# A change to a kernel

A Trainium2 kernel in raw Bass. Each change is traced through the code before it is run; then its result is given, and at the end why.

## The inputs

From the reference program:

~~~python
kernel_name = 'mk_decoder_postln_d1_seqx_r4_6172a6'
~~~

The reference program's inputs, by name, type and shape:

~~~text
x: float32 [1, 2048, 256]
ctx_1024: float32 [1, 1601, 256]
L0_attn_u: float32 [256, 16]
L0_attn_v: float32 [256, 16]
L0_attn_decay_logit: float32 [16]
L0_attn_alpha_logit: float32 [16]
L0_attn_k_base_gate_logit: float32 []
L0_attn_k_base_kernel: float32 [4]
L0_attn_proj_w: float32 [256, 256]
L0_attn_proj_b: float32 [256]
L0_attn_norm1_w: float32 [256]
L0_attn_norm2_w: float32 [256]
L0_attn_mlp_w1: float32 [256, 1024]
L0_attn_mlp_b1: float32 [1024]
L0_attn_mlp_w2: float32 [1024, 256]
L0_attn_mlp_b2: float32 [256]
L0_xattn_Wq: float32 [256, 256]
L0_xattn_Wk: float32 [256, 256]
L0_xattn_Wv: float32 [256, 256]
L0_xattn_gru_wi: float32 [768, 256]
L0_xattn_gru_wh: float32 [768, 256]
L0_xattn_gru_bi: float32 [768]
L0_xattn_gru_bh: float32 [768]
L0_xattn_slot_norm_w: float32 [256]
L0_xattn_input_norm_w: float32 [256]
L0_ffn_router_w: float32 [256, 8]
L0_ffn_router_b: float32 [8]
L0_ffn_expert_bias: float32 [8]
L0_ffn_w1: float32 [8, 256, 1024]
L0_ffn_b1: float32 [8, 1024]
L0_ffn_w2: float32 [8, 1024, 256]
L0_ffn_b2: float32 [8, 256]
~~~

## The kernel

This version passes the check below. Parts that the changes do not touch are left out, as marked.

~~~python
import math
from contextlib import ExitStack
import concourse.bass as bass
from concourse import mybir
F32 = mybir.dt.float32
F32R = mybir.dt.float32r
I32 = mybir.dt.int32
BF16 = mybir.dt.bfloat16
ALU = mybir.AluOpType
ACT = mybir.ActivationFunctionType
AX_X = mybir.AxisListType.X
P = 128
T = 2048
D = 256
DH = D // P
NT = T // P
CH = 512
NC = T // CH
TPC = CH // P
R = 16
# ... lines 21 to 24 left out
FT = F // P
# ... lines 26 to 28 left out
ITERS = 3
NE = 8
# ... lines 31 to 35 left out
def bc(ap, axis, n):
    return ap.unsqueeze(axis).broadcast_to([*ap.shape[:axis], n, *ap.shape[axis:]])
class Chain:
    def __init__(self, eng, sem, base=0):
        self.eng, self.sem, self.n, self.base = eng, sem, 0, base
# ... lines 41 to 44 left out
    def mark(self, ins):
        self.n += 1
        ins.then_inc(self.sem, 1)
        return self.base + self.n
# ... lines 49 to 68 left out
def head(nc, io, shared, psum, dest, at, first):
    ident, ones, sT = shared["ident"], shared["ones"], shared["sT"]
    xT = sT
    kq_hi, kq_lo, v_hi, v_lo = (dest[n] for n in ("kq_hi", "kq_lo", "v_hi", "v_lo"))
    wi_hi, wi_lo, wh_hi, wh_lo, rs16, bias = (dest[n] for n in ("wi_hi", "wi_lo", "wh_hi", "wh_lo", "rs16", "bias"))
    G = 3 * D
    LAST = NC - 1
    W = 2 * R + D
    NS = R + KTAP
    bank = [psum[:, i] for i in range(8)]
    place = [at["loose"]]
    def sb(name, shape, dt=F32, at=None):
# ... lines 81 to 86 left out
    def sem(name):
        shared["head_sems"].append(nc.alloc_semaphore("h_" + name))
        return shared["head_sems"][-1]
# ... lines 90 to 114 left out
    S = sb("S", [P, TPC + 1, D])
# ... lines 116 to 125 left out
    lg = sb("lg", [P, R + 1])
# ... lines 127 to 138 left out
    assert place[0] <= first["rout_w_at"], place[0]
    ss1, rs1, t1, ss2, rs2, t2, ssL, rsL, tL, nbL = (thin[:, i] for i in range(10))
    w1_hi = nc.alloc_sbuf_tensor_at("h_w1_hi", [P, DH, F], F32R, offset=at["s_hi"])
    w1_lo = nc.alloc_sbuf_tensor_at("h_w1_lo", [P, DH, F], F32R, offset=at["s_hi"] + 4 * DH * F)
    w2_hi = nc.alloc_sbuf_tensor_at("h_w2_hi", [P, FT, D], F32R, offset=at["s_lo"])
    w2_lo = nc.alloc_sbuf_tensor_at("h_w2_lo", [P, FT, D], F32R, offset=at["s_lo"] + 4 * FT * D)
    cxT = nc.alloc_sbuf_tensor_at("h_cxT", [P, DH, M], F32, offset=at["acc"])
    cx = nc.alloc_sbuf_tensor_at("h_cx", [P, MT, D], F32, offset=at["v_lo"])
# ... lines 147 to 154 stand in the diff
        sem(n) for n in ("sq_ok", "rs1_ok", "pj_mm", "pj_sb", "cats", "cat_mm", "turned", "A_mm", "A_sb", "S_mm", "S_sb", "o_mm", "h2_sb"))
    rs2_ok, n2_ok, hT_mm, hT_hi_ok, hT_lo_ok, w_hi_ok, w_lo_ok = (
        sem(n) for n in ("rs2_ok", "n2_ok", "hT_mm", "hT_hi_ok", "hT_lo_ok", "w_hi_ok", "w_lo_ok"))
    up_mm, gelu_ok, g_hi_ok, g_lo_ok, down_mm, res_ok, z_ok, ln_ok, x1_ok, x1_mm, x1_sb = (
# ... lines 159 to 164 stand in the diff
    def tok(c, j):
        return slice((c * TPC + j) * P, (c * TPC + j + 1) * P)
    def chunk(c):
        return slice(c * CH, (c + 1) * CH)
    KEYS = -(-M // CH)
    pieces = ([("wkq", h, 0, D) for h in range(DH)]
              + [("kq", h, c * CH, min(CH, M - c * CH)) for c in range(KEYS) for h in range(DH)]
              + [("wi", h, n0, min(CH, G - n0)) for n0 in range(0, G, CH) for h in range(DH)])
# ... lines 173 to 200 left out
    with block_ctx as block:
        @block.sync
# ... lines 203 to 209 stand in the diff
            load_x(0)
            sp.dma_start(pw[:, :, 0:R], io["u"].rearrange("(c p) r -> p c r", p=P)).then_inc(ld_pw, 16)
            sp.dma_start(pw[:, :, R:2 * R], io["v"].rearrange("(c p) r -> p c r", p=P)).then_inc(ld_pw, 16)
            sp.dma_start(pw[:, :, 2 * R:], io["projT"].rearrange("(c p) f -> p c f", p=P)).then_inc(ld_pw, 16)
            sp.dma_start(w1_32[:], io["mlp_w1"].rearrange("(c p) f -> p c f", p=P)).then_inc(ld_w1, 16)
            for t, name in ((wq, "Wq"), (wk, "Wk")):
                sp.dma_start(t[:], io[name].rearrange("(c p) f -> p c f", p=P)).then_inc(ld_k, 16)
            sp.dma_start(xcols[:], io["x_cols"]).then_inc(ld_k, 16)
            sp.dma_start(w2_32[:], io["mlp_w2"].rearrange("(c p) f -> p c f", p=P)).then_inc(ld_w2, 16)
            sp.dma_start(b2[:], io["mlp_b2"].partition_broadcast(P)).then_inc(ld_w2, 16)
            load_x(1)
            sp.dma_start(cxT[:], io["ctxT"].rearrange("(c p) t -> p c t", p=P)).then_inc(ld_cT, 16)
            load_x(2)
            sp.dma_start(first["rout_w"][:], io["router_w"].rearrange("(c p) e -> p c e", p=P)).then_inc(first["ld_rout"], 16)
            sp.dma_start(first["rout_b"][:, 0], io["router_b"].partition_broadcast(P)).then_inc(first["ld_rout"], 16)
            sp.dma_start(first["rout_b"][:, 1], io["expert_bias"].partition_broadcast(P)).then_inc(first["ld_rout"], 16)
            sp.wait_ge(pc_mm, BEFORE)
            sp.dma_start(wv[:], io["Wv"].rearrange("(c p) f -> p c f", p=P)).then_inc(ld_g, 16)
            sp.dma_start(wiT[:], io["gru_wiT"].rearrange("(c p) f -> p c f", p=P)).then_inc(ld_g, 16)
            sp.dma_start(whT[:], io["gru_whT"].rearrange("(c p) f -> p c f", p=P)).then_inc(ld_g, 16)
            sp.dma_start(bi[:], io["gru_cols"]).then_inc(ld_g, 16)
            sp.wait_ge(zeroed, 2)
# ... lines 232 to 249 stand in the diff
            g.step(pool.memset(taps[:], 0.0))
            g.step(pool.memset(later[:], 1.0))
# ... lines 252 to 273 left out
            pool.memset(ones[:], 1.0).then_inc(consts, 1)
# ... lines 275 to 284 left out
            pool.wait_ge(ld_w2, 32)
            for c in range(NC):
# ... lines 287 to 289 left out
                pool.tensor_tensor(x[:, c % 3], x[:, c % 3], bc(b2[:], 1, TPC), ALU.add).then_inc(res_ok, 1)
# ... lines 291 to 296 left out
        def _(act):
# ... lines 298 to 354 left out
            def apply(c):
                act.wait_ge(ln_ok, c + 1)
                for j in range(TPC):
                    act.activation(x[:, c % 3, j], x[:, c % 3, j], ACT.Identity, bias=nbL[:, j:j + 1], scale=rsL[:, j:j + 1]).then_inc(x1_ok, 1)
# ... lines 359 to 455 left out
        def _(v):
# ... lines 457 to 490 left out
            def states(c):
                rows = slice(64, 64 + NS)
# ... lines 493 to 528 left out
            def sums(c):
                v.wait_ge(down_mm, (c + 1) * FT)
                v.wait_ge(res_ok, c + 1)
                for i in range(DH):
                    v.tensor_tensor(x[:, c % 3, 2 * i:2 * i + 2], bank[6 + i].rearrange("p (t d) -> p t d", d=D),
                                    x[:, c % 3, 2 * i:2 * i + 2], ALU.add).then_inc(z_ok, 1)
            def moments(c):
                v.wait_ge(z_ok, DH * (c + 1))
                if c >= 1:
                    v.wait_ge(x1_ok, c * TPC)
                for j in range(TPC):
                    k.mark(v.bn_stats(stats[:, j], x[:, c % 3, j]))
                v.wait_ge(vchain, k.base + k.n)
                for j in range(TPC):
                    k.mark(v.bn_aggr(mv[:, j], stats[:, j]))
                v.wait_ge(vchain, k.base + k.n)
                k.step(v.tensor_scalar(ssL, mv[:, :, 1], EPS_LN, None, ALU.add))
                rsqrt_begin(v, k, rsL, ssL, tL)
# ... lines 547 to 549 left out
            def piece_lo(i):
# ... lines 551 to 557 left out
                    v.scalar_tensor_tensor(out=kq_lo[:, h, n0:n0 + n], in0=piece_source(i), scalar=xcols[:, DH + h:DH + h + 1],
                                           in1=kq_hi[:, h, n0:n0 + n].bitcast(F32), op0=ALU.mult, op1=ALU.subtract).then_inc(pc_ok, 1)
                else:
# ... lines 561 to 571 stand in the diff
                v.wait_ge(v_hi_ok, g + 1)
                k.mark(v.tensor_tensor(v_lo[:, VG[g]], cx[:, VG[g]], v_hi[:, VG[g]].bitcast(F32), ALU.subtract))
            v.memset(sg[:], 0.0).then_inc(zeroed, 1)
            v.memset(cx[:, MT - 1], 0.0).then_inc(zeroed, 1)
            v.memset(S[:], 0.0).then_inc(zeroed, 1)
# ... lines 577 to 579 left out
            k.step(v.tensor_scalar(lg[:, 0:R], sg[:, 0:R], 0.15, 1.0, ALU.max, ALU.min))
            v.tensor_scalar(lg[:, R:], sg[:, 2 * R:2 * R + 1], 0.15, 1.0, ALU.max, ALU.min).then_inc(expos, 1)
            v.wait_ge(ld_pw, 16 * 5)
# ... lines 583 to 589 left out
            v.tensor_tensor(qw[:], bc(expf[:, 1], 2, R), bc(lg[:, 0:R], 1, NSUB + 1), ALU.mult).then_inc(coef_ok, 1)
# ... lines 591 to 599 left out
            v.tensor_tensor(coef[:], coef[:], lg[:, R:], ALU.mult).then_inc(coef_ok, 1)
# ... lines 601 to 604 left out
            v.wait_ge(ld_k, 48)
# ... lines 606 to 622 left out
            for c in range(NC):
# ... lines 624 to 656 left out
                moments(c)
                if a < NC:
                    for i in range(*BORDER[c]):
                        piece_lo(i)
                    factors(c)
# ... lines 662 to 668 stand in the diff
                    piece_lo(BORDER[c][0] + 1)
                    first["rms"](v, k, 0, c - 1)
# ... lines 671 to 673 left out
                    v.wait_ge(ld_g, 64)
                    k.mark(v.tensor_tensor(bias[:, 0:2 * DH], bi[:, 0:2 * DH], bi[:, 3 * DH:5 * DH], ALU.add))
                    k.mark(v.tensor_copy(bias[:, 2 * DH:3 * DH], bi[:, 2 * DH:3 * DH]))
                    k.mark(v.tensor_copy(bias[:, 3 * DH:], bi[:, 5 * DH:]))
                    values_lo(3)
                    v.wait_ge(down_mm, NC * FT)
                    for h in range(DH):
                        first["slots_lo"](v, 0, 0, h)
                    first["slots_lo"](v, 0, LAST, 0)
# ... lines 683 to 690 stand in the diff
        def _(pe):
            def project(c):
# ... lines 693 to 713 left out
            def attend(c):
# ... lines 715 to 719 left out
                if c >= 2:
                    pe.wait_ge(x1_sb, DH * (c - 1))
# ... lines 722 to 725 left out
            def outputs(c):
                pe.wait_ge(A_sb, c + 1)
                rows = slice(64, 64 + NS)
                for j in range(TPC):
# ... lines 730 to 732 left out
                    elif c == 0:
                        pe.wait_ge(ld_pw, 16 * 5)
# ... lines 735 to 739 left out
            def turn_n2(c):
                pe.wait_ge(n2_ok, (c + 1) * TPC)
                pe.wait_ge(h2_sb, DH * (c + 1))
                for h in range(DH):
                    for j in range(TPC):
                        last = pe.transpose(bank[2 + h][:, j * P:(j + 1) * P], n2[:, j, h * P:(h + 1) * P], ident[:])
                    last.then_inc(hT_mm, 1)
            def turn_x1(c):
                pe.wait_ge(x1_ok, (c + 1) * TPC)
# ... lines 749 to 752 left out
                    pe.wait_ge(pj_sb, min(c + 3, NC) * TPC)
                for h in range(DH):
# ... lines 755 to 774 stand in the diff
                    pe.wait_ge(gelu_ok, n - 1)
                else:
# ... lines 777 to 780 left out
                fs = slice(f * P, (f + 1) * P)
# ... lines 782 to 785 left out
            def down(c, f):
# ... lines 787 to 789 left out
                    pe.wait_ge(pc_ok, EARLY)
                if f == 0 and c >= 1:
# ... lines 792 to 798 stand in the diff
                                      w2_hi[:, f], w2_lo[:, f], f == 0 and j % 2 == 0, f == FT - 1 and j % 2 == 1)
                last.then_inc(down_mm, 1)
            def piece(i):
                kind, h, n0, n = pieces[i]
                if kind == "wkq":
                    pe.wait_ge(ld_k, 48)
                    w, r = wk, wq[:]
                elif kind == "kq":
                    pe.wait_ge(pc_ok, max(BEFORE, i - 1))
                    pe.wait_ge(ld_cT, 16)
                    w, r = wkq, cxT[:, :, n0:n0 + n]
                else:
                    pe.wait_ge(pc_ok, i - 1)
                    pe.wait_ge(ld_g, 64)
# ... lines 813 to 828 left out
            for c in range(NC):
# ... lines 830 to 847 left out
                else:
                    pe.wait_ge(x1_sb, DH * LAST)
                for i in range(*BORDER[c]):
                    piece(i)
                    if c == LAST and i == BORDER[c][0] + 1:
                        pe.wait_ge(z_ok, DH * NC)
                        first["square_sums"](pe, 0, c - 1)
# ... lines 855 to 868 stand in the diff
    LAST = NC - 1
    AHEAD = 4
    with ExitStack() as ctx:
        def sem(name):
            return ctx.enter_context(nc.semaphore("x_" + name))
        psum = ctx.enter_context(nc.psum_tensor("x_psum", [P, 8, CH], F32))
        bank = [psum[:, i] for i in range(8)]
        base = -(-nc.sbuf_base // 32) * 32
        place = [base]
        offset = {}
        def sb(name, shape, dt=F32, at=None):
# ... lines 880 to 899 left out
        bias = sb("bias", [P, 4 * DH])
# ... lines 901 to 911 left out
        e_at = here()
# ... lines 913 to 915 left out
        x1_last_at = here()
        keep_at = [x1_last_at + 4 * TPC * D]
        def kept_sb(name, shape):
            at = keep_at[0]
            keep_at[0] = at + 4 * math.prod(shape[1:])
            return nc.alloc_sbuf_tensor_at("x_" + name, shape, F32, offset=at)
        rout_w, rout_b, rout_sum = kept_sb("rout_w", [P, DH, NE]), kept_sb("rout_b", [P, 2, NE]), kept_sb("rout_sum", [P, NE])
        lg, part = kept_sb("lg", [P, NT, NE]), kept_sb("part", [P, TPC, NE])
        c_stats, c_mv = kept_sb("c_stats", [P, TPC, 6]), kept_sb("c_mv", [P, TPC, 2])
        c_nb, c_rs, c_tmp = (kept_sb(n, [P, cols]) for n, cols in (("c_nb", NT), ("c_rs", NT), ("c_tmp", TPC)))
# ... lines 926 to 936 stand in the diff
        U = [sb(f"U{c}", [P, DH, CH], at=e_at + 4 * 2 * CH * c) for c in range(2)]
        diag = sb("diag", [P, CH], at=E3_at + 4 * 12 * CH)
        row = sb("row", [1, T], at=e_at + 4 * 6 * CH)
# ... lines 940 to 943 left out
        def chunk(c):
            return slice(c * CH, (c + 1) * CH)
# ... lines 946 to 957 left out
        NS, NP, GH = len(order), MT * NC, NC * DH
        (s_ok, s_hi_ok, s_lo_ok, sq_ok, sum_ok, stat_mm, rs_ok, rs_stored, diag_ok, bc_mm, rsb_last) = (
            sem(n) for n in ("s_ok", "s_hi_ok", "s_lo_ok", "sq_ok", "sum_ok", "stat_mm", "rs_ok", "rs_stored", "diag_ok", "bc_mm", "rsb_last"))
        rsb_ok = [sem(f"rsb_ok{c}") for c in range(LAST)]
        (score_mm, scaled, neg_ok, exp_ok, inv_ok, p_hi_ok, p_lo_ok, acc_ok, upd_mm) = (
            sem(n) for n in ("score_mm", "scaled", "neg_ok", "exp_ok", "inv_ok", "p_hi_ok", "p_lo_ok", "acc_ok", "upd_mm"))
        (U_ok, row_mm, row_taken, row_stored, row_back, row_ok, rows_stored, mult_ok, u_hi_ok, u_lo_ok) = (
            sem(n) for n in ("U_ok", "row_mm", "row_taken", "row_stored", "row_back", "row_ok", "rows_stored", "mult_ok", "u_hi_ok", "u_lo_ok"))
        p32_ok = [sem(f"p32_ok{part}") for part in range(2)]
        rinv_ok = [sem(f"rinv_ok{c}") for c in range(NC)]
        (hn_mm, r_mm, in_mm, z_mm, r_ok, z_ok, n_ok, hr_ok, arg_ok, vchain) = (
            sem(n) for n in ("hn_mm", "r_mm", "in_mm", "z_mm", "r_ok", "z_ok", "n_ok", "hr_ok", "arg_ok", "vchain"))
        dest = dict(kq_hi=kq_hi, kq_lo=kq_lo, v_hi=v_hi, v_lo=v_lo, wi_hi=wi_hi, wi_lo=wi_lo, wh_hi=wh_hi,
                    wh_lo=wh_lo, rs16=rs16, bias=bias)
        def squares(act, v, c, h):
            if v > 0:
                act.wait_ge(s_ok, (v - 1) * GH + c * DH + h + 1)
            if c > 0 and h == 0:
                act.wait_ge(stat_mm, v * NC + c)
            act.activation(sq[:, h], sT[:, h, chunk(c)], ACT.Square).then_inc(sq_ok, 1)
        def slots_hi(act, v, c, h):
            if v > 0:
                act.wait_ge(s_ok, (v - 1) * GH + c * DH + h + 1)
                act.wait_ge(z_mm, (v - 1) * GH + (c + 1) * DH)
            act.activation(s_hi[:, h, chunk(c)], sT[:, h, chunk(c)], ACT.Copy).then_inc(s_hi_ok, 1)
        def slots_lo(vec, v, c, h):
            vec.wait_ge(s_hi_ok, v * GH + c * DH + h + 1)
            vec.tensor_tensor(s_lo[:, h, chunk(c)], sT[:, h, chunk(c)], s_hi[:, h, chunk(c)].bitcast(F32), ALU.subtract).then_inc(s_lo_ok, 1)
        def add_squares(pool, v, c):
            pool.wait_ge(sq_ok, v * GH + (c + 1) * DH)
# ... lines 988 to 994 left out
        def rms(vec, k, v, c, b=6):
# ... lines 996 to 1001 left out
            else:
                vec.tensor_tensor(diag[:].rearrange("p (n j) -> p j n", j=TPC), bc(ident[:], 1, TPC), bc(st[:, 1, tiles], 2, P), ALU.mult).then_inc(diag_ok, 1)
        def spread_rs(sp, v, c):
# ... lines 1005 to 1008 left out
                sp.wait_ge(mult_ok, (v - 1) * NC + c + 1)
            sp.dma_start(rsb[:, chunk(c)], io["thin_rs"][v, c].partition_broadcast(P)).then_inc(rsb_ok[c], 16)
# ... lines 1011 to 1017 stand in the diff
        def tiles_of(c):
            return slice(c * TPC, (c + 1) * TPC)
        @block.scalar
        def _(act):
            def apply(c):
# ... lines 1023 to 1029 stand in the diff
                    src = e[0:n, m % AHEAD, chunk(c)] if c < KEEP else E3[0:n, m]
                    act.activation(p_hi[0:n, slot], src, ACT.Copy).then_inc(p_hi_ok, 1)
                def updates_hi(c):
                    act.wait_ge(mult_ok, it * NC + c + 1)
                    if c >= 2:
                        act.wait_ge(z_mm, it * GH + DH * (c - 1))
# ... lines 1036 to 1041 left out
                act.activation(rsb[:, chunk(LAST)], bank[6], ACT.Copy).then_inc(rsb_last, 1)
                def exponentials(m):
                    n = MROWS[m]
                    act.wait_ge(neg_ok, it * MT + m + 1)
                    act.activation(e[0:n, m % AHEAD], e[0:n, m % AHEAD], ACT.Exp, bias=inv[0:n, m, 0:1],
                                   accum_out=mx[0:n, m % AHEAD, NC:NC + 1]).then_inc(exp_ok, 1)
                    act.activation(E3[0:n, m], E3[0:n, m], ACT.Exp, bias=inv[0:n, m, 0:1],
                                   accum_out=mx[0:n, m % AHEAD, NC + 1:NC + 2]).then_inc(exp_ok, 1)
                def normalised(m, part):
# ... lines 1051 to 1053 left out
                    act.activation(t, t, ACT.Copy, scale=inv[0:n, m, 2:3]).then_inc(p32_ok[part], 1)
# ... lines 1055 to 1093 left out
                more = it + 1 < ITERS
                for c in range(NC):
                    for h in range(DH):
                        i = it * GH + c * DH + h
                        r, z, arg, new = (gates[:, h, j] for j in range(4))
                        act.wait_ge(r_mm, i + 1)
                        if i - it * GH >= 2:
                            act.wait_ge(s_ok, i - 1)
                        act.activation(r, bank[3], ACT.Sigmoid, bias=bias[:, h:h + 1]).then_inc(r_ok, 1)
                        if more and c >= 1 and h == 0:
                            squares(act, it + 1, c - 1, 1)
                            slots_hi(act, it + 1, c - 1, 1)
                        if h == 1 and c + 1 < NC:
# ... lines 1107 to 1134 stand in the diff
                v.wait_ge(vchain, k.base + k.n)
            def logits(c):
                ts = tiles_of(c)
# ... lines 1138 to 1147 stand in the diff
            for it in range(ITERS):
                def scale_scores(i):
                    m, c = order[i]
# ... lines 1151 to 1173 left out
                def inverse(m):
                    n = MROWS[m]
                    v.wait_ge(exp_ok, (it * MT + m + 1) * 2)
# ... lines 1177 to 1264 left out
                more = it + 1 < ITERS
                for c in range(NC):
                    for h in range(DH):
# ... lines 1268 to 1276 left out
                        k.step(v.scalar_tensor_tensor(out=arg, in0=bank[2], scalar=bias[:, 3 * DH + h:3 * DH + h + 1], in1=r,
                                                      op0=ALU.add, op1=ALU.mult))
                        v.sem_inc(hr_ok, 1)
                        if more and c >= 1 and h == 0:
                            slots_lo(v, it + 1, c - 1, 0)
                            slots_lo(v, it + 1, c - 1, 1)
                        v.wait_ge(in_mm, i + 1)
# ... lines 1284 to 1301 stand in the diff
            for it in range(ITERS):
                sp.wait_ge(row_taken, it + 1)
# ... lines 1304 to 1310 left out
                for c in range(NC):
                    sp.dma_start(rinvb[:, chunk(c)], io["thin_inv"][it, chunk(c)].partition_broadcast(P)).then_inc(rinv_ok[c], 16)
                if it + 1 < ITERS:
                    for c in range(LAST):
# ... lines 1315 to 1323 stand in the diff
                if ex == NE - 1:
                    sp.wait_ge(mult_ok, ITERS * NC)
                sp.dma_start(w1[:, ex], io["w1"][ex].rearrange("(c p) f -> p c f", p=P)).then_inc(shared["ld_e"], 16)
            rows, totals = (io[n][0:T].rearrange("(t p) d -> p t d", p=P) for n in ("x2", "totals"))
            for c in range(LAST):
                sp.wait_ge(x2_ok, TPC * (c + 1))
                sp.dma_start(rows[:, tiles_of(c), 0:D], x2_rows[c][:]).then_inc(kept, 16)
                sp.dma_start(totals[:, tiles_of(c)], x2_rows[c][:]).then_inc(kept, 16)
            sp.wait_ge(kept, 16 * 2 * LAST)
# ... lines 1333 to 1340 left out
        def _(pe):
            for it in range(ITERS):
                def score(i):
# ... lines 1344 to 1349 left out
                    elif it >= 1 and b == 2:
                        pe.wait_ge(hr_ok, it * GH)
                    elif it >= 1 and b == 3:
                        pe.wait_ge(r_ok, it * GH)
                    elif it >= 1:
                        pe.wait_ge(mult_ok, it * NC)
                    for h in range(DH):
                        pe.wait_ge(s_lo_ok, it * GH + c * DH + h + 1)
# ... lines 1358 to 1368 left out
                for i in range(len(lead)):
                    if i == SUMS_AT:
                        square_sums(pe, it, LAST)
                    if i == SPREAD_AT:
                        pe.wait_ge(diag_ok, it + 1)
                        pe.matmul(bank[6], ones[:], diag[:], start=True, stop=True).then_inc(bc_mm, 1)
                    score(i)
                for m in range(AHEAD, MT + AHEAD):
# ... lines 1377 to 1379 left out
                    for c in range(KEEP):
                        if m == AHEAD and c == 0:
                            pe.wait_ge(scaled, it * NS + 5)
                        if m == AHEAD and it >= 1 and c == 1:
                            pe.wait_ge(arg_ok, it * GH)
                            pe.wait_ge(z_ok, it * GH)
# ... lines 1386 to 1398 left out
                def gate(b, e_from, h, c, parts, counted):
                    cols = slice(e_from * D + h * P, e_from * D + (h + 1) * P)
                    slots = [(wh_hi, wh_lo, s_hi[:, k, chunk(c)], s_lo[:, k, chunk(c)], k) for k in range(DH)]
                    updates = [(wi_hi, wi_lo, u_part(p_hi, c)[:, k], u_part(p_lo, c)[:, k], k) for k in range(DH)]
                    steps = slots * ("s" in parts) + updates * ("u" in parts)
                    for i, (w_hi, w_lo, x_hi, x_lo, k) in enumerate(steps):
                        if "u" in parts and i == len(steps) - DH:
                            pe.wait_ge(u_lo_ok, it * NC + c + 1)
                        last = three_pass(pe, bank[b], w_hi[:, k, cols], w_lo[:, k, cols], x_hi, x_lo,
# ... lines 1408 to 1427 stand in the diff
                        i = c * DH + h
                        if i == 0:
                            pe.wait_ge(row_taken, it + 1)
                        else:
                            pe.wait_ge(hr_ok, it * GH + i)
                        gate(2, 2, h, c, "s", hn_mm)
                        if i > 0:
                            pe.wait_ge(r_ok, it * GH + i)
# ... lines 1436 to 1442 stand in the diff
                        gate(4, 2, h, c, "u", in_mm)
                        if i > 0:
                            pe.wait_ge(z_ok, it * GH + i)
                        gate(5, 1, h, c, "su", z_mm)
                if it + 1 == ITERS:
                    turn_rows(LAST)
            pe.wait_ge(z_ok, ITERS * GH)
            pe.wait_ge(arg_ok, ITERS * GH)
SLOTS = 256
SH = SLOTS // P
TOP = 2
TILES = T * TOP // SLOTS + NE - 1
ROWS = TILES * SLOTS
# ... lines 1456 to 1458 left out
def route(nc, io, shared):
    ident, ones, sT = shared["ident"], shared["ones"], shared["sT"]
    emap, token_of, row_of, which = shared["emap"], shared["token_of"], shared["row_of"], shared["which"]
    w2, b1, b2, ld_e = (shared[n] for n in ("w2", "b1", "b2", "ld_e"))
    KT = TOP * NT
    def quarter(g):
        return slice(g * KT // 4, (g + 1) * KT // 4)
    with ExitStack() as ctx:
        def sb(name, shape, dt=F32):
            return ctx.enter_context(nc.sbuf_tensor("r_" + name, shape, dt))
# ... lines 1469 to 1475 stand in the diff
        lane_i = sb("lane_i", [P, P], I32)
        row_i = sb("row_i", [P, TOP, NT], I32)
        spare_i = sb("spare_i", [P, PLACES], I32)
        earlier, tile_f, lane, row, spare = (sb(n, t.shape) for n, t in (
            ("earlier", earlier_i), ("tile_f", tile_no), ("lane", lane_i), ("row", row_i), ("spare", spare_i)))
        warm = sb("warm", [P, 1])
        red = sb("red", [P, NT])
        pr = sb("pr", [P, NT, NE])
        left = sb("left", [P, NT, NE])
# ... lines 1485 to 1494 left out
        pf = sb("pf", [P, TOP, NT])
# ... lines 1496 to 1500 left out
        gate, gate_rows = sb("gate", [P, TOP, NT]), sb("gate_rows", [P, NT, TOP])
        found, empty, folded = sb("found", [P, PLACES]), sb("empty", [P, PLACES]), sb("folded", [P, PLACES])
# ... lines 1503 to 1525 stand in the diff
            g = Chain(pool, gchain)
            g.step(pool.memset(tri[:], 1.0))
# ... lines 1528 to 1532 left out
            pool.iota(row_i[:], pattern=[[T, TOP], [P, NT]], base=1, channel_multiplier=1).then_inc(consts, 1)
            pool.iota(spare_i[:], pattern=[[P, PLACES]], base=T + 1, channel_multiplier=1).then_inc(consts, 1)
# ... lines 1535 to 1541 left out
            for q in range(4):
                ks = quarter(q)
                pool.wait_ge(in_column_ok, q + 1)
                pool.tensor_tensor(column_is[:, ks], in_column[:, ks], bc(row_kt[:, ks], 2, PLACES), ALU.mult).then_inc(column_ok, 1)
        @block.scalar
        def _(act):
# ... lines 1548 to 1556 stand in the diff
            k.step(v.tensor_reduce(red[:], lg[:], AX_X, ALU.max))
            v.tensor_tensor(lg[:], lg[:], bc(red[:], 2, NE), ALU.subtract).then_inc(sub_ok, 1)
            v.wait_ge(exp_ok, 1)
            k.step(v.tensor_reduce(red[:], pr[:], AX_X, ALU.add))
            k.step(v.reciprocal(red[:], red[:]))
            k.step(v.tensor_tensor(pr[:], pr[:], bc(red[:], 2, NE), ALU.mult))
            v.wait_ge(consts, 12)
            for i in range(TOP):
# ... lines 1565 to 1576 left out
            for i in range(TOP):
                v.tensor_tensor(gate_rows[:, :, i], gate[:, i], red[:], ALU.mult).then_inc(gates_ok, 1)
# ... lines 1579 to 1637 left out
def experts(nc, io, shared):
    ident, sT, emap = shared["ident"], shared["sT"], shared["emap"]
# ... lines 1640 to 1643 left out
    with ExitStack() as ctx:
        def sb(name, shape, dt=F32):
            return ctx.enter_context(nc.sbuf_tensor("e_" + name, shape, dt))
        def sem(name):
            return ctx.enter_context(nc.semaphore("e_" + name))
        bank = [ctx.enter_context(nc.psum_tensor(f"e_bank{i}", [P, CH], F32)) for i in range(8)]
# ... lines 1650 to 1661 left out
        tokens, rows = sb("tokens", [P, 2 * SH], I32), sb("rows", [P, 2 * SH], I32)
# ... lines 1663 to 1671 left out
        def _(sp):
# ... lines 1673 to 1676 left out
            totals = io["totals"][0:T].rearrange("(t p) d -> p t d", p=P)
# ... lines 1678 to 1732 left out
        def _(act):
# ... lines 1734 to 1740 left out
            def body(i, slot, n, first=False, last=False):
# ... lines 1742 to 1747 left out
                for f in range(FP):
# ... lines 1749 to 1751 left out
                    for a in range(2):
                        act.activation(g32[f % 2][:, a], bank[1 + f % 2][:, a * SLOTS:(a + 1) * SLOTS], ACT.Gelu,
                                       bias=b1[:, bass.ds(ex * FT + (2 * f + a), 1)]).then_inc(g32_ok, 1)
# ... lines 1755 to 1868 left out
def last_norm(nc, io, shared):
    x2, loaded = shared["rows_back"], shared["loaded"]
    SPLIT = 10
    GROUPS = [(0, 5), (5, 10), (10, 13), (13, 16)]
    with ExitStack() as ctx:
        def sb(name, shape, dt=F32):
            return ctx.enter_context(nc.sbuf_tensor("c_" + name, shape, dt))
        def sem(name):
            return ctx.enter_context(nc.semaphore("c_" + name))
        stats, mv = sb("stats", [P, NT, 6]), sb("mv", [P, NT, 2])
        nb, rs, tmp = sb("nb", [P, NT]), sb("rs", [P, NT]), sb("tmp", [P, NT])
        vchain, norm_ok, out_act, out_dve, stored = (sem(n) for n in ("vchain", "norm_ok", "out_act", "out_dve", "stored"))
# ... lines 1881 to 1897 left out
        def _(v):
# ... lines 1899 to 1914 left out
            for t in range(GROUPS[3][0], NT):
                v.tensor_scalar(x2[:, t], x2[:, t], rs[:, t:t + 1], nb[:, t:t + 1], ALU.mult, ALU.add).then_inc(out_dve, 1)
def program(nc, io):
    with ExitStack() as ctx:
        def sb(name, shape, dt=F32):
            return ctx.enter_context(nc.sbuf_tensor(name, shape, dt))
        shared = {"ident": sb("ident", [P, P]), "ones": sb("ones", [P, P]), "sT": sb("sT", [P, DH, T]), "head_sems": []}
        shared["loaded"] = [ctx.enter_context(nc.semaphore(f"loaded{c}")) for c in range(NC)]
        shared |= {"kept": ctx.enter_context(nc.semaphore("kept")), "ld_e": ctx.enter_context(nc.semaphore("ld_e"))}
# ... lines 1924 to 1934 left out
def kernel(**inputs):
# ... lines 1936 to 1956 left out
        "router_w": a["L0_ffn_router_w"], "router_b": a["L0_ffn_router_b"], "expert_bias": a["L0_ffn_expert_bias"],
        "w1": a["L0_ffn_w1"], "w2": a["L0_ffn_w2"], "b1_cols": columns("L0_ffn_b1"), "b2": a["L0_ffn_b2"],
# ... lines 1959 to 1965 stand in the diff
    program(nc, io)
    r = run_bass_kernel_spmd(nc, [{f"in_{k}": v for k, v in send.items()}], core_ids=[0])
    return r.results[0]["out"].reshape(1, T, D)
~~~

## The check

Each version is built for the chip and then run in the instruction-level simulator with its race detector on. The run must end, and the outputs must be finite and agree with the reference within bounds. A version can fail by a data race, a semaphore race, a deadlock, NaN or inf, wrong values, a read of memory that it has not written, or a refusal by the build. The simulator fills memory that was never written with NaN and refuses most reads of bytes that still belong to an earlier tile.

## Change 1, to the kernel above

~~~diff
--- before.py
+++ after.py
@@ -147,8 +147,8 @@
     wiT = nc.alloc_sbuf_tensor_at("h_wiT", [P, DH, G], F32, offset=at["wi_lo"])
     whT = nc.alloc_sbuf_tensor_at("h_whT", [P, DH, G], F32, offset=at["wh_lo"])
     ld_x = [sem(f"ld_x{c}") for c in range(NC)]
-    ld_t, ld_pw, ld_w1, ld_w2, ld_k, ld_cT, ld_c, ld_g, x1_out, zeroed = (
-        sem(n) for n in ("ld_t", "ld_pw", "ld_w1", "ld_w2", "ld_k", "ld_cT", "ld_c", "ld_g", "x1_out", "zeroed"))
+    ld_t, ld_pw, ld_w1, ld_w2, ld_k, ld_cT, ld_c, ld_g, zeroed = (
+        sem(n) for n in ("ld_t", "ld_pw", "ld_w1", "ld_w2", "ld_k", "ld_cT", "ld_c", "ld_g", "zeroed"))
     consts, masked, gchain, gammas, expos, coef_ok, coef_in, pw_ok, kw_ok = (
         sem(n) for n in ("consts", "masked", "gchain", "gammas", "expos", "coef_ok", "coef_in", "pw_ok", "kw_ok"))
     sq_ok, rs1_ok, pj_mm, pj_sb, cats, cat_mm, turned, A_mm, A_sb, S_mm, S_sb, o_mm, h2_sb = (
@@ -159,6 +159,7 @@
         sem(n) for n in ("up_mm", "gelu_ok", "g_hi_ok", "g_lo_ok", "down_mm", "res_ok", "z_ok", "ln_ok", "x1_ok", "x1_mm", "x1_sb"))
     pc_mm, pc_hi, pc_ok, v32_ok, v_hi_ok, wh_hi_ok = (
         sem(n) for n in ("pc_mm", "pc_hi", "pc_ok", "v32_ok", "v_hi_ok", "wh_hi_ok"))
+    sums_mm = sem("sums_mm")
     vchain, stat_mm = first["vchain"], first["stat_mm"]
     def rows_of(t):
         return t.rearrange("(t p) d -> p t d", p=P)
@@ -203,7 +204,6 @@
         def _(sp):
             def load_x(c):
                 if c >= 3:
-                    sp.wait_ge(x1_out, 16 * (c - 2))
                     sp.wait_ge(x1_mm, DH * (c - 2))
                 sp.dma_start(x[:, c % 3], rows_of(io["x"])[:, c * TPC:(c + 1) * TPC]).then_inc(ld_x[c], 16)
                 sp.dma_start(xT[:, :, chunk(c)], io["xT"].rearrange("(c p) t -> p c t", p=P)[:, :, chunk(c)]).then_inc(ld_x[c], 16)
@@ -232,18 +232,17 @@
             sp.dma_start(cx[:, 0:MT - 1], io["ctx"][0:(MT - 1) * P].rearrange("(t p) d -> p t d", p=P)).then_inc(ld_c, 16)
             sp.dma_start(cx[0:MROWS[-1], MT - 1], io["ctx"][(MT - 1) * P:]).then_inc(ld_c, 16)
             def store_x1(c):
-                sp.wait_ge(x1_ok, (c + 1) * TPC)
-                sp.dma_start(rows_of(io["x1"])[:, c * TPC:(c + 1) * TPC], x[:, c % 3]).then_inc(x1_out, 16)
+                sp.wait_ge(x1_sb, DH * (c + 1))
+                sp.dma_start(io["x1T"].rearrange("(c p) t -> p c t", p=P)[:, :, chunk(c)], sT[:, :, chunk(c)]).then_inc(first["x1_out"], 16)
+            load_x(3)
             store_x1(0)
-            load_x(3)
             store_x1(1)
             sp.wait_ge(pc_mm, 10)
             first["spread_rs"](sp, 0, 0)
+            first["spread_rs"](sp, 0, 1)
             store_x1(2)
-            first["spread_rs"](sp, 0, 1)
             first["spread_rs"](sp, 0, 2)
             store_x1(3)
-            sp.wait_ge(x1_out, 16 * NC)
         @block.gpsimd
         def _(pool):
             g = Chain(pool, gchain)
@@ -561,11 +560,6 @@
                     v.wait_ge(pc_mm, i + 1 if h == DH - 1 else i + 2)
                     v.scalar_tensor_tensor(out=wi_lo[:, h, n0:n0 + n], in0=piece_source(i), scalar=xcols[:, h:h + 1],
                                            in1=wi_hi[:, h, n0:n0 + n].bitcast(F32), op0=ALU.mult, op1=ALU.subtract).then_inc(pc_ok, 1)
-            def take_logits(c):
-                v.wait_ge(first["raw_mm"], c + 1)
-                if c == 0:
-                    v.tensor_copy(first["rout_sum"][:], bank[7][:, TPC * NE:(TPC + 1) * NE])
-                v.tensor_copy(first["lg"][:, c * TPC:(c + 1) * TPC], bank[7][:, 0:TPC * NE].rearrange("p (t e) -> p t e", e=NE)).then_inc(first["raw_ok"], 1)
             def values32(g):
                 v.tensor_tensor(cx[:, VG[g]], cx[:, VG[g]], bc(crs[:, VG[g]], 2, D), ALU.mult).then_inc(v32_ok, 1)
             def values_lo(g):
@@ -662,7 +656,6 @@
                     turned_lo(a)
                     if c >= 1:
                         first["rms"](v, k, 0, c - 1)
-                        take_logits(c - 1)
                 else:
                     factors(c)
                     piece_lo(BORDER[c][0])
@@ -683,8 +676,8 @@
                     for cc in range(1, LAST):
                         for h in range(DH):
                             first["slots_lo"](v, 0, cc, h)
-                    take_logits(LAST - 1)
-                    take_logits(LAST)
+                    v.wait_ge(sums_mm, 1)
+                    k.mark(v.tensor_copy(first["rout_sum"][:], bank[7][:, 0:NE]))
                     k.step(v.tensor_tensor(first["rout_b"][:, 0], first["rout_b"][:, 0], first["rout_b"][:, 1], ALU.add))
             dest["steps"] = k.n
         @block.tensor
@@ -755,20 +748,6 @@
                     for j in range(TPC):
                         last = pe.transpose(x1_bank(c, h)[:, j * P:(j + 1) * P], x[:, c % 3, j, h * P:(h + 1) * P], ident[:])
                     last.then_inc(x1_mm, 1)
-            def raw_logits(c):
-                pe.wait_ge(x1_sb, DH * (c + 1))
-                pe.wait_ge(z_ok, DH * min(c + 2, NC))
-                if c == 0:
-                    pe.wait_ge(first["ld_rout"], 48)
-                    for h in range(DH):
-                        pe.matmul(bank[7][:, TPC * NE:(TPC + 1) * NE], ones[:], first["rout_w"][:, h], start=(h == 0), stop=(h == DH - 1))
-                if c == LAST:
-                    pe.wait_ge(first["raw_ok"], LAST)
-                for j in range(TPC):
-                    for h in range(DH):
-                        last = pe.matmul(bank[7][:, j * NE:(j + 1) * NE], sT[:, h, tok(c, j)], first["rout_w"][:, h],
-                                         start=(h == 0), stop=(h == DH - 1))
-                last.then_inc(first["raw_mm"], 1)
             def up(c, f):
                 n = c * FT + f
                 if n >= 2:
@@ -792,7 +771,6 @@
                     pe.wait_ge(z_ok, DH * c)
                 if f == 0 and c >= 2:
                     pe.wait_ge(first["rs_ok"], c - 1)
-                    pe.wait_ge(first["raw_ok"], c - 1)
                 for j in range(TPC):
                     js = slice(j * P, (j + 1) * P)
                     last = three_pass(pe, bank[6 + j // 2][:, (j % 2) * D:(j % 2 + 1) * D], g_hi[:, n % 2, js], g_lo[:, n % 2, js],
@@ -855,14 +833,15 @@
                 if c >= 1 and a < NC:
                     pe.wait_ge(z_ok, DH * (c + 1))
                     first["square_sums"](pe, 0, c - 1)
-                    raw_logits(c - 1)
                 if a < NC:
                     turn_n2(a)
                     if a + 1 < NC:
                         project(a + 1)
+            pe.wait_ge(first["ld_rout"], 48)
+            for h in range(DH):
+                last = pe.matmul(bank[7][:, 0:NE], ones[:], first["rout_w"][:, h], start=(h == 0), stop=(h == DH - 1))
+            last.then_inc(sums_mm, 1)
             turn_x1(LAST)
-            raw_logits(LAST - 1)
-            raw_logits(LAST)
 def cross_attention(nc, io, shared):
     ident, ones, sT = shared["ident"], shared["ones"], shared["sT"]
     G = 3 * D
@@ -926,11 +905,13 @@
         assert keep_at[0] <= 229368, keep_at[0]
         x2_rows = [nc.alloc_sbuf_tensor_at(f"x_x2_{c}", [P, TPC, D], F32, offset=e_at + 4 * 2 * CH * 3 + 4 * TPC * D * c) for c in range(LAST)]
         x2_rows.append(nc.alloc_sbuf_tensor_at(f"x_x2_{LAST}", [P, TPC, D], F32, offset=x1_last_at))
-        ld_rout, raw_mm, raw_ok, turn_mm, added, logit_mm, norm_ok, x2_ok = (
-            sem(n) for n in ("ld_rout", "raw_mm", "raw_ok", "turn_mm", "added", "logit_mm", "norm_ok", "x2_ok"))
+        x1_cols = [nc.alloc_sbuf_tensor_at(f"x_x1_{c}", [P, DH, CH], F32, offset=e_at + 4 * 2 * CH * 3 + 4 * TPC * D * c) for c in range(LAST)]
+        x1_cols.append(nc.alloc_sbuf_tensor_at(f"x_x1_{LAST}", [P, DH, CH], F32, offset=x1_last_at))
+        ld_rout, x1_out, turn_mm, added, logit_mm, norm_ok, x2_ok = (
+            sem(n) for n in ("ld_rout", "x1_out", "turn_mm", "added", "logit_mm", "norm_ok", "x2_ok"))
         x1_back = [sem(f"x1_back{c}") for c in range(NC)]
         kept = shared["kept"]
-        shared |= {"lg": lg, "x2_last": x2_rows[LAST], "nb_last": c_nb, "rs_last": c_rs, "high": x1_last_at}
+        shared |= {"lg": lg, "x2_last": x2_rows[LAST], "high": x1_last_at}
         gates = sb("gates", [P, 2, 4, CH], at=E3_at)
         sq = sb("sq", [P, DH, CH], at=E3_at + 4 * 8 * CH)
         u32 = [sb("u32_0", [P, DH, CH], at=e_at + 4 * 4 * CH), sb("u32_1", [P, DH, CH], at=E3_at + 4 * 10 * CH)]
@@ -1011,7 +992,7 @@
         head(nc, io, shared, psum, dest, offset | {"loose": loose}, dict(
             squares=squares, slots_hi=slots_hi, slots_lo=slots_lo, add_squares=add_squares, square_sums=square_sums,
             rms=rms, rs_ok=rs_ok, spread_rs=spread_rs, vchain=vchain, stat_mm=stat_mm, rout_w=rout_w, rout_b=rout_b,
-            rout_sum=rout_sum, lg=lg, rout_w_at=x1_last_at + 4 * TPC * D, ld_rout=ld_rout, raw_mm=raw_mm, raw_ok=raw_ok))
+            rout_sum=rout_sum, rout_w_at=x1_last_at + 4 * TPC * D, ld_rout=ld_rout, x1_out=x1_out))
         steps0 = dest["steps"]
         nc.clear_and_free_semaphores(shared["head_sems"])
         block = ctx.enter_context(nc.Block())
@@ -1023,7 +1004,7 @@
                 act.wait_ge(norm_ok, c + 1)
                 for j in range(TPC):
                     t = c * TPC + j
-                    act.activation(x2_rows[c][:, j], x2_rows[c][:, j], ACT.Identity, bias=c_nb[:, t:t + 1], scale=c_rs[:, t:t + 1]).then_inc(x2_ok, 1)
+                    act.activation(x2_rows[c][:, j], bank[6 + j // 2][:, j % 2 * D:(j % 2 + 1) * D], ACT.Identity, bias=c_nb[:, t:t + 1], scale=c_rs[:, t:t + 1]).then_inc(x2_ok, 1)
             for it in range(ITERS):
                 def weights_hi(j, m, c, slot):
                     n = MROWS[m]
@@ -1107,28 +1088,21 @@
                             updates_hi(c + 1)
                         act.wait_ge(arg_ok, i + 1)
                         act.activation(new, arg, ACT.Tanh, bias=bias[:, 2 * DH + h:2 * DH + h + 1]).then_inc(n_ok, 1)
-                        if not more and (c, h) == (LAST, 1):
-                            apply(1)
                         act.wait_ge(z_mm, i + 1)
                         act.activation(z, bank[5], ACT.Sigmoid, bias=bias[:, DH + h:DH + h + 1]).then_inc(z_ok, 1)
-                        if not more and (c, h) == (LAST - 1, 1):
-                            apply(0)
+                        if not more and (c, h) in ((2, 0), (2, 1), (3, 0)):
+                            apply(c + h - 2 if c < LAST else 2)
                         if more and h == 1:
                             squares(act, it + 1, c, 0)
                             slots_hi(act, it + 1, c, 0)
-            apply(2)
+            apply(LAST)
         @block.vector
         def _(v):
             k = Chain(v, vchain, steps0)
-            def add_rows(c):
-                v.wait_ge(x1_back[c], 16)
-                for i in range(DH):
-                    v.wait_ge(turn_mm, c * DH + i + 1)
-                    v.tensor_tensor(x2_rows[c][:, 2 * i:2 * i + 2], bank[6 + i].rearrange("p (t d) -> p t d", d=D),
-                                    x2_rows[c][:, 2 * i:2 * i + 2], ALU.add).then_inc(added, 1)
-                v.wait_ge(added, DH * (c + 1))
+            def moments(c):
+                v.wait_ge(turn_mm, c + 1)
                 for j in range(TPC):
-                    k.mark(v.bn_stats(c_stats[:, j], x2_rows[c][:, j]))
+                    k.mark(v.bn_stats(c_stats[:, j], bank[6 + j // 2][:, j % 2 * D:(j % 2 + 1) * D]))
                 v.wait_ge(vchain, k.base + k.n)
                 for j in range(TPC):
                     k.mark(v.bn_aggr(c_mv[:, j], c_stats[:, j]))
@@ -1138,10 +1112,10 @@
                 k.step(v.tensor_scalar(c_nb[:, ts], c_mv[:, :, 1], EPS_LN, None, ALU.add))
                 rsqrt_steps(v, k, c_rs[:, ts], c_nb[:, ts], c_tmp[:])
                 v.wait_ge(logit_mm, c + 1)
-                k.mark(v.tensor_tensor(lg[:, ts], bank[0][:, c * TPC * NE:(c + 1) * TPC * NE].rearrange("p (t e) -> p t e", e=NE), lg[:, ts], ALU.add))
                 k.step(v.scalar_tensor_tensor(out=c_nb[:, ts], in0=c_mv[:, :, 0], scalar=-1.0, in1=c_rs[:, ts], op0=ALU.mult, op1=ALU.mult))
                 v.sem_inc(norm_ok, 1)
-                k.mark(v.tensor_tensor(lg[:, ts], lg[:, ts], bc(c_rs[:, ts], 2, NE), ALU.mult))
+                k.mark(v.tensor_tensor(lg[:, ts], bank[0][:, c * TPC * NE:(c + 1) * TPC * NE].rearrange("p (t e) -> p t e", e=NE),
+                                       bc(c_rs[:, ts], 2, NE), ALU.mult))
                 k.step(v.tensor_tensor(part[:], bc(c_nb[:, ts], 2, NE), bc(rout_sum[:], 1, TPC), ALU.mult))
                 k.step(v.tensor_tensor(part[:], part[:], bc(rout_b[:, 0], 1, TPC), ALU.add))
                 k.step(v.tensor_tensor(lg[:, ts], lg[:, ts], part[:], ALU.add))
@@ -1284,18 +1258,24 @@
                         v.tensor_tensor(arg, arg, bank[4], ALU.add).then_inc(arg_ok, 1)
                         if h == 0 and c + 2 < NC:
                             normed(c + 2)
-                        if not more and (c, h) in ((2, 0), (3, 0), (3, 1)):
-                            logits(c + h - 2)
                         if not more and (c, h) in ((1, 1), (2, 1), (3, 0)):
-                            add_rows(c - 1)
+                            moments(c - 1)
+                        if not more and (c, h) in ((2, 0), (2, 1), (3, 0)):
+                            logits(c + h - 2 if c < LAST else 2)
                         v.wait_ge(n_ok, i + 1)
+                        if i == 0:
+                            v.wait_ge(x1_out, 16 * NC)
                         k.step(v.tensor_tensor(s, s, new, ALU.subtract))
                         v.wait_ge(z_ok, i + 1)
                         k.step(v.tensor_tensor(s, s, z, ALU.mult))
                         v.tensor_tensor(s, s, new, ALU.add).then_inc(s_ok, 1)
+                        if not more:
+                            v.wait_ge(s_ok, i + 1)
+                            v.wait_ge(x1_back[c], 16)
+                            v.tensor_tensor(s, s, x1_cols[c][:, h], ALU.add).then_inc(added, 1)
                 if more:
                     slots_lo(v, it + 1, LAST, 0)
-            add_rows(LAST)
+            moments(LAST)
             logits(LAST)
         @block.sync
         def _(sp):
@@ -1315,9 +1295,10 @@
                         spread_rs(sp, it + 1, c)
             sp.wait_ge(acc_ok, ITERS * MT * 2)
             sp.wait_ge(p_lo_ok, (ITERS - 1) * NP + MT * KEEP)
-            x1 = io["x1"].rearrange("(t p) d -> p t d", p=P)
+            sp.wait_ge(x1_out, 16 * NC)
+            x1 = io["x1T"].rearrange("(c p) t -> p c t", p=P)
             for c in range(NC):
-                sp.dma_start(x2_rows[c][:], x1[:, tiles_of(c)]).then_inc(x1_back[c], 16)
+                sp.dma_start(x1_cols[c][:], x1[:, :, chunk(c)]).then_inc(x1_back[c], 16)
             sp.wait_ge(upd_mm, ITERS * NP)
             sp.wait_ge(row_mm, ITERS)
             for ex in range(NE):
@@ -1408,20 +1389,20 @@
                                           i == 0, i == len(steps) - 1)
                     last.then_inc(counted, 1)
                 def turn_rows(c):
-                    pe.wait_ge(s_ok, it * GH + (c + 1) * DH)
                     pe.wait_ge(mult_ok, (it + 1) * NC)
                     if c >= 1:
-                        pe.wait_ge(added, c * DH)
-                    tok = [slice((c * TPC + j) * P, (c * TPC + j + 1) * P) for j in range(TPC)]
-                    for j in range(TPC):
-                        for h in range(DH):
-                            last = pe.transpose(bank[6 + j // 2][:, (j % 2) * D + h * P:(j % 2) * D + (h + 1) * P], sT[:, h, tok[j]], ident[:])
-                        if j % 2 == 1:
+                        pe.wait_ge(x2_ok, c * TPC)
+                    for h in range(DH):
+                        pe.wait_ge(added, c * DH + h + 1)
+                        for j in range(TPC):
+                            tok = slice((c * TPC + j) * P, (c * TPC + j + 1) * P)
+                            last = pe.transpose(bank[6 + j // 2][:, (j % 2) * D + h * P:(j % 2) * D + (h + 1) * P], sT[:, h, tok], ident[:])
+                        if h == DH - 1:
                             last.then_inc(turn_mm, 1)
-                    for j in range(TPC):
-                        for h in range(DH):
-                            last = pe.matmul(bank[0][:, (c * TPC + j) * NE:(c * TPC + j + 1) * NE], sT[:, h, tok[j]], rout_w[:, h],
-                                             start=(h == 0), stop=(h == DH - 1))
+                        for j in range(TPC):
+                            tok = slice((c * TPC + j) * P, (c * TPC + j + 1) * P)
+                            last = pe.matmul(bank[0][:, (c * TPC + j) * NE:(c * TPC + j + 1) * NE], sT[:, h, tok], rout_w[:, h],
+                                             start=(h == 0 and j == 0), stop=(h == DH - 1 and j == TPC - 1))
                     last.then_inc(logit_mm, 1)
                 for c in range(NC):
                     for h in range(DH):
@@ -1436,7 +1417,7 @@
                         gate(3, 0, h, c, "su", r_mm)
                         if c >= 1 and h == 1 and it + 1 < ITERS:
                             square_sums(pe, it + 1, c - 1)
-                        if it + 1 == ITERS and (c, h) in ((1, 1), (2, 0), (3, 0)):
+                        if it + 1 == ITERS and (c, h) in ((1, 1), (2, 1), (3, 0)):
                             turn_rows(c - 1)
                         if i > 0:
                             pe.wait_ge(arg_ok, it * GH + i)
@@ -1469,7 +1450,7 @@
         def sem(name):
             return ctx.enter_context(nc.semaphore("r_" + name))
         bank = [ctx.enter_context(nc.psum_tensor(f"r_bank{i}", [P, CH], F32)) for i in range(8)]
-        lg, x2, nb, rs, kept = (shared[n] for n in ("lg", "x2_last", "nb_last", "rs_last", "kept"))
+        lg, x2, kept = (shared[n] for n in ("lg", "x2_last", "kept"))
         tri = sb("tri", [P, P])
         earlier_i = sb("earlier_i", [P, NE], I32)
         tile_no = sb("tile_no", [P, TILES], I32)
@@ -1503,23 +1484,20 @@
         found_i = sb("found_i", [P, PLACES], I32)
         assert nc.sbuf_base <= shared["high"]
         consts, gchain, vchain = (sem(n) for n in ("consts", "gchain", "vchain"))
-        x2_ok, sub_ok, exp_ok = (sem(n) for n in ("x2_ok", "sub_ok", "exp_ok"))
+        sub_ok, exp_ok = (sem(n) for n in ("sub_ok", "exp_ok"))
         sel_ok, pos_mm, in_column_ok, column_ok, lane_ok, found_mm = (
             sem(n) for n in ("sel_ok", "pos_mm", "in_column_ok", "column_ok", "lane_ok", "found_mm"))
         gates_ok = sem("gates_ok")
         block = ctx.enter_context(nc.Block())
         @block.sync
         def _(sp):
+            rows, totals = (io[n][0:T].rearrange("(t p) d -> p t d", p=P) for n in ("x2", "totals"))
+            sp.dma_start(rows[:, NT - TPC:, 0:D], x2[:]).then_inc(kept, 16)
+            sp.dma_start(totals[:, NT - TPC:], x2[:]).then_inc(kept, 16)
             sp.dma_start(b1[:], io["b1_cols"]).then_inc(ld_e, 16)
             sp.dma_start(b2[:], io["b2"].rearrange("e d -> (e d)").partition_broadcast(P)).then_inc(ld_e, 16)
             for e in range(NE):
                 sp.dma_start(w2[:, e], io["w2"][e].rearrange("(c p) f -> p c f", p=P)).then_inc(ld_e, 16)
-            rows, totals = (io[n][0:T].rearrange("(t p) d -> p t d", p=P) for n in ("x2", "totals"))
-            sp.wait_ge(x2_ok, TPC)
-            sp.dma_start(rows[:, NT - TPC:, 0:D], x2[:]).then_inc(kept, 16)
-            sp.dma_start(totals[:, NT - TPC:], x2[:]).then_inc(kept, 16)
-            sp.wait_ge(gates_ok, TOP)
-            sp.dma_start(rows[:, :, D:], gate_rows[:]).then_inc(kept, 16)
             sp.wait_ge(kept, 16 * (2 * NC + 1))
         @block.gpsimd
         def _(pool):
@@ -1548,9 +1526,8 @@
             act.activation(warm[:], ones[:, 0:1], ACT.Exp)
             act.wait_ge(sub_ok, 1)
             act.activation(pr[:], lg[:], ACT.Exp).then_inc(exp_ok, 1)
-            for j in range(TPC):
-                t = NT - TPC + j
-                act.activation(x2[:, j], x2[:, j], ACT.Identity, bias=nb[:, t:t + 1], scale=rs[:, t:t + 1]).then_inc(x2_ok, 1)
+            act.wait_ge(gates_ok, TOP)
+            act.dma_start(io["x2"].rearrange("(t p) d -> p t d", p=P)[:, :, D:], gate_rows[:]).then_inc(kept, 16)
         @block.vector
         def _(v):
             k = Chain(v, vchain)
@@ -1959,7 +1936,7 @@
     }
     nc = bacc.Bacc("TRN2", target_bir_lowering=False, num_devices=1, dynamic_dma_scratch_size=4096)
     io = {k: nc.dram_tensor(f"in_{k}", v.shape, F32, kind="ExternalInput").ap() for k, v in send.items()}
-    for name, shape in (("x1", (T, D)), ("x2", (T, D + TOP)), ("totals", (T + ROWS, D)),
+    for name, shape in (("x1T", (D, T)), ("x2", (T, D + TOP)), ("totals", (T + ROWS, D)),
                         ("thin_row", (ITERS, T)), ("thin_rs", (ITERS, NC, CH)), ("thin_inv", (ITERS, T))):
         io[name] = nc.dram_tensor(f"scratch_{name}", shape, F32).ap()
     io["out"] = nc.dram_tensor("out", (T, D), F32, kind="ExternalOutput").ap()
~~~

### Trace

1. Hunks in order.
 - Head semaphores: local `x1_out` removed, `sums_mm` added.
 - Head sync: `load_x(3)` no longer waits for a store. `store_x1` now stores sT columns to `x1T`. One `spread_rs` is moved and the final `x1_out` wait is gone.
 - Head vector: `take_logits` is removed and `rout_sum` comes from bank 7 columns 0..7.
 - Head PE: `raw_logits` and one `raw_ok` wait are removed; the sums matmuls come after the loop.
 - Cross allocations: `x1_cols` aliases `x2_rows`; `x1_out` becomes an `x_` semaphore; `nb_last` and `rs_last` are dropped.
 - Cross ACT: `apply` reads banks 6/7 and runs at (2,0), (2,1), (3,0) and the end.
 - Cross vector: `moments` reads banks 6/7, `logits` reads bank 0 after `norm_ok`, and x1 is added into sT.
 - Cross sync: waits `x1_out` and loads `x1_cols`.
 - Cross PE: `turn_rows` is reordered and its bank 0 flags change.
 - Route: the last x2 stores are issued at once; ACT issues the gate DMA.
 - DRAM: `x1` becomes `x1T` of shape (D, T).

2. Does `load_x(3)` overwrite live x? It waits `x1_mm >= 2`. That count is reached when both transposes of x slot 0 for chunk 0 are complete, and they follow `x1_ok >= 4`. The old store of that slot no longer exists. The xT half goes to sT chunk 3, while `store_x1(0)` reads chunk 0. Closed by `sp.wait_ge(x1_mm, DH * (c - 2))`.

3. Does the store read complete data? `sp.wait_ge(x1_sb, DH * (c + 1))` gives 2, 4, 6, 8 for the four chunks. The view of `x1T` as (c p) t matches sT[:, h, chunk]. On the sync queue, `spread_rs(0,1)` now precedes `store_x1(2)`. It depends on the statistics of chunk 1, which are made at c = 2 and do not depend on that store.

4. The head can end with stores in flight. `head_sems` are cleared, but `x1_out` now comes from the cross `sem`, so no clear meets its increments. The next printed writer of sT is the vector update, and `if i == 0: v.wait_ge(x1_out, 16 * NC)` holds it to 64. Four stores of 16 make exactly 64, so an intermediate count cannot satisfy it. The DRAM read also waits for 64.

5. Bank 7 in the head: PE waits `z_ok >= DH * NC` inside the last trip, so `sums` has read banks 6 and 7. Then two matmuls write columns 0..7, with start on h = 0. The vector waits `sums_mm >= 1`. Could `turn_x1(LAST)` after it use bank 7? `x1_bank` is left out. The old `raw_logits(LAST - 1)` wrote bank 7 after `turn_x1(LAST)` while waiting for `x1_sb` only up to 6, so a bank 7 transpose there could have been overwritten. This points away from bank 7 without proving it. `rout_b` loads are covered: PE waited `ld_rout` 48 before `sums_mm`.

6. `x1_cols[c]` is DH*CH*4 = 4096 bytes, equal to TPC*D*4 = 4096, at the same offsets as `x2_rows[c]`. Loads are issued after the `acc_ok` and `p_lo_ok` waits, as before. Readers wait `x1_back[c] >= 16`. ACT overwrites these bytes in `apply(c)` after `norm_ok >= c + 1`, which follows `turn_mm`, which follows `added >= 2c + 2`, that is both vector reads. Closed.

7. Last-iteration schedule, looking for a cycle.
 - PE (1,1): `turn_rows(0)` needs added 2, made by vector (0,0) and (0,1). Vector (1,1) runs `moments(0)` after `in_mm`.
 - Vector (2,0): `logits(0)` gives `norm_ok` 1. ACT (2,0) applies 0 after its z, giving `x2_ok` 4.
 - PE (2,1): `turn_rows(1)` needs `x2_ok` 4 and added 4; both come from earlier trips. Vector (2,1) runs moments and logits 1. ACT (2,1) applies 1, giving 8.
 - PE (3,0): `turn_rows(2)` needs 8 and added 6. Vector (2,1) reaches added 6 after z of (2,1), which ACT does before `apply(1)`.
 - Final `turn_rows(3)` needs 12 and added 8; ACT (3,0) gives 12. Both sides end with index 3.
 No cycle.

8. Banks 6/7: transposes of c + 1 wait for `x2_ok`, which counts ACT's reads of c. Those reads follow `norm_ok`, after the `bn_stats` reads. Vector and ACT reads are therefore also ordered between themselves. Each has one PSUM tensor input and an SBUF output, legal for both engines.

9. Bank 0 flags: for c, the matmul h = 0, j = 0 starts and clears the bank's bits. The h = 0 matmuls for j = 1..3 find clear bits and overwrite. All four h = 1 matmuls find set bits and add. The Trainium skill's PSUM page allows this idiom, and earlier columns keep their data. This is correct where the old start per j with h outermost would also have cleared its neighbours.

10. Bank 0 order: the vector does `v.sem_inc(norm_ok, 1)` and only then reads bank 0 into `lg`. Can PE write bank 0 meanwhile? `turn_rows(1)` waits `x2_ok >= 4`, which depends on `norm_ok` 1, and `added` 3 and 4, made at (1,0) and (1,1). None follows the read in `logits(0)` at (2,0). PE's earlier waits in (2,1), `hr_ok` and `r_ok` at `it * GH + 5`, also come from before that read. So no printed wait orders the read of columns 0..31 against the write of columns 32..63. `turn_rows(2)`, h = 0, has the same gap; its h = 1 part and `turn_rows(3)` are held by `added`.

11. How close is that gap? The bytes are disjoint, so no value changes. The read is the next vector instruction after the increment and covers 32 elements. PE must wait for four ACT activations of 256 elements, each about 186 + 0.833*256 ns or more by the ScalarE page. An overlap in time is very unlikely, but the PSUM page asks for a guard per bank and quadrant. A checker judging banks by ordering alone would report it.

12. Vector chain: the `lg` mark is covered by the later `k.step` before the final add. `c_mv` from `moments(c)` is used by `logits(c)` before the next `moments`. `s_ok >= i + 1` guards the in-place x1 add.

13. Route: x2 last is complete at the end of the cross block. Its `kept` increments are 6 before route, 2 on sync and 1 on ACT, or 9*16 = 16*(2*NC + 1). The gate DMA waits `gates_ok >= TOP`. The `ld_e` total is unchanged.

14. Weighing: sizes, values, waits and semaphore counts agree. The riskiest new data access is the vector overwriting sT while x1 stores read it, closed by `v.wait_ge(x1_out, 16 * NC)`. The remaining doubt is the unordered sharing of bank 0 on disjoint columns, separated in time by four activations. The forecast is a pass, with a race report as the main alternative.

Verdict before the run: it passes the check (chance of passing: 66 in 100).

### Result

The version failed with a data race.

~~~text
PsumBankConflict: PSUM bank conflict (core 0): PE WRITE(x_psum) and the earlier DVE READ(x_psum) both use PSUM bank 0, partitions 0-31, and nothing orders them: the earlier instruction is DVE instruction #1385 and engine PE is only synchronized with DVE instructions through #1384.
Prior Instruction I-5754 : DVE TensorTensor out=[dt.float32@x_lg_75_set:[[128, 128], [1, 32]]] in=[dt.float32@x_psum_set:[[4096, 128], [1, 32]], dt.float32@x_c_rs_80_set:[[16, 128], [1, 4], [0, 8]]] op=AluOpType.mult  update:S[x_vchain]++1
Current Instruction I-9597 :  PE Matmult out=[dt.float32@x_psum_set+32:[[4096, 128], [1, 8]]] in=[dt.float32@x_rout_w_72_set:[[16, 128], [1, 8]], dt.float32@sT_set+512:[[4096, 128], [1, 128]]] start_tensor_calc=True stop_tensor_calc=False tile_size=(128, 128) tile_position=(0, 0) 
~~~

## Trying a fix

Step 10 of the trace found this fault. DVE #1385, the `ALU.mult` read of `x_psum` columns 0-31, is the first after `norm_ok`; PE's write at `x_psum+32` is synchronized only through #1384. The read has to precede `v.sem_inc(norm_ok, 1)`.

~~~diff
--- before.py
+++ after.py
@@ -1113,8 +1113,8 @@
                 rsqrt_steps(v, k, c_rs[:, ts], c_nb[:, ts], c_tmp[:])
                 v.wait_ge(logit_mm, c + 1)
+                k.mark(v.tensor_tensor(lg[:, ts], bank[0][:, c * TPC * NE:(c + 1) * TPC * NE].rearrange("p (t e) -> p t e", e=NE),
+                                       bc(c_rs[:, ts], 2, NE), ALU.mult))
                 k.step(v.scalar_tensor_tensor(out=c_nb[:, ts], in0=c_mv[:, :, 0], scalar=-1.0, in1=c_rs[:, ts], op0=ALU.mult, op1=ALU.mult))
                 v.sem_inc(norm_ok, 1)
-                k.mark(v.tensor_tensor(lg[:, ts], bank[0][:, c * TPC * NE:(c + 1) * TPC * NE].rearrange("p (t e) -> p t e", e=NE),
-                                       bc(c_rs[:, ts], 2, NE), ALU.mult))
                 k.step(v.tensor_tensor(part[:], bc(c_nb[:, ts], 2, NE), bc(rout_sum[:], 1, TPC), ALU.mult))
                 k.step(v.tensor_tensor(part[:], part[:], bc(rout_b[:, 0], 1, TPC), ALU.add))
~~~

The read is marked on `vchain`, and the following `k.step` likely waits for it before `norm_ok` rises. ACT then raises `x2_ok`, for which `turn_rows(c + 1)` waits before writing bank 0, so every chunk is covered. The multiply needs only `c_rs` and `logit_mm`, both ready. The chain count is unchanged and no new wait can form a cycle. The remaining risk is a later fault in the route block hidden by this stop. Chance of passing: 88 in 100.

The patched version passed the check.

The run confirms that the printed race is gone and that no other shows; the patched version was not run on a chip. The patch cures the fault: `norm_ok` now follows the bank 0 read, which relies on left-out `Chain` lines, as the forecast's "likely" says. It gives up the overlap of that read with ACT's `apply`. A PE wait on `vchain` for the read, before `turn_rows` writes bank 0, would also do. The rest of the change stays.

## Why change 1 failed

The rule comes from the message and the PSUM page: accesses conflict per bank and quadrant, even at disjoint columns.

Before the change, `turn_rows(1)` ran at (2, 0), ahead of the `in_mm` increment awaited before `logits(0)`. `turn_rows(2)` waited `added` 4, raised after that read.

On a chip a real overlap would raise `PSUM_COLLISION`. Four activations separate the read's issue from the write, so whether it would ever occur is unclear and not run.

The trace in hindsight. Step 10 found the exact pair, and also the same gap for h = 0 of `turn_rows(2)`, which the patched version closes too. Step 11 went wrong: it noted that a checker judging by ordering "would report it", then let "An overlap in time is very unlikely" decide. The check names a race detector, and four activations are delay, not a wait. Its sentence "The bytes are disjoint, so no value changes" was false too: by the PSUM page a colliding read mostly returns wrong data even when the two accesses touch disjoint columns of the bank.

The original's protection was not traced. The diff did two things at once: it moved `turn_rows(1)` to (2, 1), and it put the bank 0 read after the `norm_ok` increment, where the old `logits` had read first. Either hunk, read against the other, shows that the new `x2_ok` wait does not cover the read. Step 14 ranked a closed sT access above this open one. The counts in steps 7 and 13 hold.

To carry over. When a PE write or another engine's access to the same PSUM bank and quadrant is moved, find the wait that puts one after the completion of the other; where the read comes first, the write must wait for something raised after the read itself. An increment issued just before the read orders nothing after it, and disjoint columns or a long delay do not replace that wait.
